# A change to a kernel

A Trainium2 kernel in Tile for eight cores. Each change is traced through the code before it is run; then its result is given, and at the end why.

## The reference

~~~python
import numpy as np
import jax
import jax.numpy as jnp
def _softmax(x, axis=-1):
    return jax.nn.softmax(x, axis=axis)
def _gelu(x):
    return jax.nn.gelu(x, approximate=True)
def _silu(x):
    return jax.nn.silu(x)
def _sigmoid(x):
    return jax.nn.sigmoid(x)
def _layernorm(x, axis=-1, eps=1e-05):
    m = jnp.mean(x, axis=axis, keepdims=True)
    v = jnp.var(x, axis=axis, keepdims=True)
    return (x - m) / jnp.sqrt(v + eps)
def _scatter_add(tgt, idx, src, axis=0):
    return tgt.at[idx].add(src)
def _segment_sum(src, seg, n):
    return jax.ops.segment_sum(src, seg, n)
kernel_name = 'mk_adj_resnorm_d2_adj_r2_95c6bc'
def setup_float32(seed: int=0):
    np.random.seed(seed)
    _w = jnp.asarray
    def _rec_inputs():
        import jax
        import jax.numpy as jnp
        _gk = jax.random.key(0)
        x = -0.0002928 + 1 * jax.random.normal(jax.random.fold_in(_gk, 1), (2048, 512), jnp.float32)
        _a = jax.random.bernoulli(jax.random.fold_in(_gk, 2), 0.00390625, (2048, 2048))
        _a = jnp.logical_or(_a, jnp.swapaxes(_a, -1, -2))
        _a = jnp.logical_or(_a, jnp.eye(2048, dtype=bool))
        _af = _a.astype(jnp.float32)
        adj = _af
        return (x, adj)
    x, adj = _rec_inputs()
    def _L0_gnn_setup():
        import jax, jax.numpy as jnp
        import numpy as np
        N = 2048
        D_IN = 512
        H = 16
        DH = D_IN // H
        ALPHA = 0.2
        MASK_VAL = -65500.0
        key = jax.random.key(0)
        ks = jax.random.split(key, 7)
        x = jax.random.normal(ks[0], (N, D_IN), dtype=jnp.float32)
        adj = jax.random.randint(ks[1], (N, N), 0, 2).astype(jnp.float32)
        s = 1.0 / np.sqrt(D_IN)
        W_seq = jax.random.normal(ks[2], (D_IN, D_IN), dtype=jnp.float32) * s
        a1 = jax.random.normal(ks[3], (DH,), dtype=jnp.float32) / np.sqrt(DH)
        a2 = jax.random.normal(ks[4], (DH,), dtype=jnp.float32) / np.sqrt(DH)
        W_out = jax.random.normal(ks[5], (D_IN, D_IN), dtype=jnp.float32) * s
        b_out = jax.random.normal(ks[6], (D_IN,), dtype=jnp.float32) * 0.01
        return {'x': x, 'adj': adj, 'W_seq': W_seq, 'a1': a1, 'a2': a2, 'W_out': W_out, 'b_out': b_out}
    _L0_gnn_all = _L0_gnn_setup()
    _L0_gnn_in = {k: v for k, v in _L0_gnn_all.items() if k in ('W_seq', 'a1', 'a2', 'W_out', 'b_out')}
    del _L0_gnn_all
    def _L1_gnn_setup():
        import jax, jax.numpy as jnp
        import numpy as np
        N = 4096
        D = 512
        def adjacent_mat(adj):
            adj = adj + jnp.eye(adj.shape[0], dtype=adj.dtype)
            deg = jnp.sum(adj, axis=1)
            dinv = jnp.where(deg > 0, deg ** (-0.5), 0.0).astype(adj.dtype)
            return dinv[:, None] * adj * dinv[None, :]
        key = jax.random.key(0)
        k1, k2 = jax.random.split(key)
        x = jax.random.normal(k1, (N, D), dtype=jnp.float32)
        Coefficient2 = 1e-08 * jnp.ones((N, N), dtype=jnp.float32)
        A = jax.random.uniform(k2, (N, N), dtype=jnp.float32)
        return {'x': x, 'Coefficient2': Coefficient2, 'A': A}
    _L1_gnn_all = _L1_gnn_setup()
    _L1_gnn_in = {k: v for k, v in _L1_gnn_all.items() if k in ()}
    del _L1_gnn_all
    return {'x': x, 'adj': adj, 'L0_gnn_W_seq': _L0_gnn_in['W_seq'], 'L0_gnn_a1': _L0_gnn_in['a1'], 'L0_gnn_a2': _L0_gnn_in['a2'], 'L0_gnn_W_out': _L0_gnn_in['W_out'], 'L0_gnn_b_out': _L0_gnn_in['b_out']}
def reference_float32(x, adj, L0_gnn_W_seq, L0_gnn_a1, L0_gnn_a2, L0_gnn_W_out, L0_gnn_b_out):
    import jax
    import jax.numpy as jnp
    def _L0_gnn_ref(x, adj, W_seq, a1, a2, W_out, b_out):
        import jax, jax.numpy as jnp
        import numpy as np
        N = 2048
        D_IN = 512
        H = 16
        DH = D_IN // H
        ALPHA = 0.2
        MASK_VAL = -65500.0
        seq = (x @ W_seq).reshape(N, H, DH)
        score1 = jnp.einsum('nhd,d->hn', seq, a1)
        score2 = jnp.einsum('nhd,d->hn', seq, a2)
        scores = score1[:, :, None] + score2[:, None, :]
        scores = jax.nn.leaky_relu(scores, negative_slope=ALPHA)
        scores = scores + (1.0 - adj)[None, :, :] * MASK_VAL
        attn = jax.nn.softmax(scores, axis=-1)
        hidden = jnp.einsum('hij,jhd->ihd', attn, seq).reshape(N, D_IN)
        hidden = hidden @ W_out + b_out
        return jax.nn.elu(hidden)
    def _L1_gnn_ref(x, Coefficient2, A):
        import jax, jax.numpy as jnp
        import numpy as np
        N = 4096
        D = 512
        def adjacent_mat(adj):
            adj = adj + jnp.eye(adj.shape[0], dtype=adj.dtype)
            deg = jnp.sum(adj, axis=1)
            dinv = jnp.where(deg > 0, deg ** (-0.5), 0.0).astype(adj.dtype)
            return dinv[:, None] * adj * dinv[None, :]
        A_c = jax.lax.stop_gradient(A)
        adj = adjacent_mat((A_c + A_c.T) * 0.5)
        y = Coefficient2 @ adj
        y = y @ x
        return y
    x = _layernorm(x + _L0_gnn_ref(x, adj, L0_gnn_W_seq, L0_gnn_a1, L0_gnn_a2, L0_gnn_W_out, L0_gnn_b_out), axis=-1)
    x = _layernorm(x + _L1_gnn_ref(x, adj, adj), axis=-1)
    return x
_drawn_inputs = setup_float32
def setup_float32(seed=0):
    import zlib
    import numpy as np
    out = dict(_drawn_inputs(seed))
    spreads = {}
    factors = {}
    for name, (base, spread) in spreads.items():
        noise = np.random.default_rng([zlib.crc32(name.encode()), seed]).standard_normal(out[name].shape)
        drawn = base * np.exp(spread * noise) if base else spread * noise
        out[name] = jnp.asarray(drawn.astype(out[name].dtype))
    for name, factor in factors.items():
        out[name] = (out[name] * factor).astype(out[name].dtype)
    return out
def setup_inputs():
    return {k: jnp.asarray(v).astype(jnp.bfloat16) for k, v in setup_float32(0).items()}
def reference(**inputs):
    out = reference_float32(**{k: v.astype(jnp.float32) for k, v in inputs.items()})
    return jax.tree.map(lambda v: v.astype(jnp.bfloat16), out)
~~~

## The kernel

This version passes the check below.

~~~python
from concourse import mybir
import concourse.bass as bass
from concourse.masks import make_identity
A = mybir.AluOpType
AF = mybir.ActivationFunctionType
BF = mybir.dt.bfloat16
F32 = mybir.dt.float32
AX = mybir.AxisListType
N, D, H, DH = 2048, 512, 16, 32
NI = 256
CLAMP = 40.0
PATTERN = ("CBAA", "CBAB", "CBAA", "CBAB", "CBAA", "CBAB", "CBAC", "CBAA")
def input_shard_spec():
    return {"x": (("core_a", "core_b", "hbm"), None)}
def kernel(tc, ins, outs):
    nc = tc.nc
    x, adj, W, a1, a2, Wo, bo = (ins[k] for k in (
        "x", "adj", "L0_gnn_W_seq", "L0_gnn_a1", "L0_gnn_a2", "L0_gnn_W_out", "L0_gnn_b_out"))
    out = outs[0]
    with (
        tc.sbuf_pool(name="const", bufs=1) as cp,
        tc.sbuf_pool(name="big", bufs=1) as bp,
        tc.sbuf_pool(name="work", bufs=2) as wp,
        tc.sbuf_pool(name="relu", bufs=4) as rp,
        tc.sbuf_pool(name="R", bufs=5) as Rp,
        tc.psum_pool(name="pu", bufs=6) as pu,
        tc.psum_pool(name="pacc", bufs=1) as pacc,
    ):
        pm = pu
        xI = bp.tile([128, 2, 512], BF, name="xI")
        nc.sync.dma_start(out=xI[:], in_=x[:, :].rearrange("(t p) f -> p t f", p=128))
        ab = cp.tile([128, 2, DH], BF, name="ab")
        nc.scalar.dma_start(out=ab[:, 0, :], in_=a1[:].partition_broadcast(128))
        nc.scalar.dma_start(out=ab[:, 1, :], in_=a2[:].partition_broadcast(128))
        Wt = bp.tile([128, 4, 512], BF, name="Wt")
        nc.sync.dma_start(out=Wt[:], in_=W[:, :].rearrange("(t p) f -> p t f", p=128))
        pid = nc.sync.partition_id()
        arow = bp.tile([128, 2, N], BF, name="arow")
        for t in range(2):
            nc.sync.dma_start(out=arow[:, t, :], in_=adj[bass.ds(pid * NI + t * 128, 128), :])
        acl = bp.tile([128, 16, NI], BF, name="acl")
        nc.sync.dma_start(out=acl[:], in_=adj[:, bass.ds(pid * NI, NI)].rearrange("(t p) f -> p t f", p=128))
        ident = cp.tile([128, 128], BF, name="ident")
        make_identity(nc, ident[:])
        ones_bf = cp.tile([128, 128], BF, name="ones_bf")
        nc.vector.memset(ones_bf[:], 1.0)
        mhalf = cp.tile([128, 2], F32, name="mhalf")
        nc.vector.memset(mhalf[:], -0.5)
        Gpad = cp.tile([128, 2, 2, 128], BF, name="Gpad")
        nc.vector.memset(Gpad[:], 0.0)
        nc.vector.memset(Gpad[:].rearrange("p a t (r c) -> p (a t r) c", c=32)[:, :, 4:5], 1.0)
        ohs = cp.tile([128, 5], F32, name="ohs")
        nc.vector.tensor_reduce(out=ohs[:], in_=ident[:].rearrange("p (r c) -> p c r", r=4)[:, 0:5, :], axis=AX.X, op=A.add)
        neg4 = cp.tile([128, 1], F32, name="neg4")
        nc.vector.tensor_scalar(out=neg4[:], in0=ohs[:, 4:5], scalar1=-1.0, scalar2=None, op0=A.mult)
        xT = bp.tile([128, 4, NI], BF, name="xT")
        for kk in range(2):
            pt = pm.tile([128, 2, 256], BF, tag="m")
            for k in range(2):
                for t in range(2):
                    nc.tensor.transpose(pt[:, k, t * 128:(t + 1) * 128], xI[:, t, (2 * kk + k) * 128:(2 * kk + k + 1) * 128], ident[:])
            if kk:
                nc.scalar.copy(xT[:, 2:4, :], pt[:])
            else:
                nc.vector.tensor_copy(xT[:, 0:2, :], pt[:])
        Vown = bp.tile([128, 2, H, DH + 1], BF, name="Vown")
        sc = cp.tile([128, 2, 2, H], F32, name="sc")
        s2c = cp.tile([128, 2, H], F32, name="s2c")
        Fih = cp.tile([128, 2, H], F32, name="Fih")
        GTown = bp.tile([128, NI], BF, name="GTown")
        CT = bp.tile([128, NI], BF, name="CT")
        sq = []
        def scores(a, t):
            pr = wp.tile([128, H, DH], F32, tag="pr", name=f"pr{a}{t}")
            nc.vector.tensor_tensor(out=pr[:], in0=sq[t][:].rearrange("p (h d) -> p h d", h=H),
                                    in1=ab[:, a, :].unsqueeze(1).to_broadcast([128, H, DH]), op=A.mult)
            nc.vector.tensor_reduce(out=sc[:, a, t, :], in_=pr[:], axis=AX.X, op=A.add)
            nc.scalar.activation(Gpad[:, a, t, :].rearrange("p (r c) -> p r c", c=32)[:, :, 0:4],
                                 sc[:, a, t, :].rearrange("p (r q) -> p r q", r=4), AF.Exp, scale=0.8)
        def padT(a, dst):
            pt = pm.tile([128, 256], BF, tag="m", name=f"padT{a}")
            for t in range(2):
                nc.tensor.transpose(pt[:, t * 128:(t + 1) * 128], Gpad[:, a, t, :], ident[:])
            nc.scalar.copy(dst, pt[:])
        for t in range(2):
            ps = pm.tile([128, 512], F32, tag="m", name=f"seq{t}")
            for k in range(4):
                nc.tensor.matmul(ps[:], lhsT=xT[:, k, t * 128:(t + 1) * 128], rhs=Wt[:, k, :], start=(k == 0), stop=(k == 3))
            sq.append(ps)
            scores(1, t)
            nc.vector.tensor_scalar(out=s2c[:, t, :], in0=sc[:, 1, t, :], scalar1=CLAMP, scalar2=-CLAMP, op0=A.min, op1=A.max)
            nc.scalar.activation(Fih[:, t, :], s2c[:, t, :], AF.Exp, scale=0.2)
            nc.vector.tensor_tensor(out=Vown[:, t, :, 0:DH], in0=ps[:].rearrange("p (h d) -> p h d", h=H),
                                    in1=Fih[:, t, :].unsqueeze(2).to_broadcast([128, H, DH]), op=A.mult)
            nc.scalar.copy(Vown[:, t, :, DH], Fih[:, t, :])
        padT(1, GTown[:])
        GT = bp.tile([128, 8, NI], BF, name="GT")
        V = bp.tile([128, 2, 8, H * (DH + 1)], BF, name="V")
        Z = bp.tile([128, 2, 8, 512], BF, name="Z")
        Y = bp.tile([128, 2, 8, 512], BF, name="Y")
        O = bp.tile([128, 2, 8, 512], BF, name="O")
        cc_cm = tc.collective(replica_groups=[list(range(8))], shared_outs=[GT[:], V[:], Z[:], Y[:], O[:]], sems=9)
        with cc_cm as cc:
            sm = cc.sems
            cc.remote_dma_broadcast_einops(GT[:], GTown[:], remote_sem=sm[0], repeat="R p f -> S p R f")
            for t in range(2):
                cc.remote_dma_broadcast_einops(V[:, t], Vown[:, t].rearrange("p h d -> p (h d)"), remote_sem=sm[1 + t], repeat="R p f -> S p R f")
            for t in range(2):
                scores(0, t)
            padT(0, CT[:])
            rhsA = bp.tile([128, 4, NI], BF, name="rhsA")
            for q in range(4):
                rhs_done = nc.vector.tensor_scalar(out=rhsA[:, q, :], in0=CT[:], scalar1=ohs[:, q:q + 1], scalar2=neg4[:], op0=A.mult, op1=A.add)
            adjT = bp.tile([128, 16, NI], BF, name="adjT")
            SumT = bp.tile([128, 16, NI], BF, name="SumT")
            for j4 in range(4):
                pt = pm.tile([128, 4, 256], BF, tag="m", name=f"at{j4}")
                for jj in range(4):
                    for t in range(2):
                        nc.tensor.transpose(pt[:, jj, t * 128:(t + 1) * 128], arow[:, t, (4 * j4 + jj) * 128:(4 * j4 + jj + 1) * 128], ident[:])
                if j4 % 2:
                    nc.vector.tensor_copy(adjT[:, 4 * j4:4 * j4 + 4, :], pt[:])
                else:
                    nc.scalar.copy(adjT[:, 4 * j4:4 * j4 + 4, :], pt[:])
            for j4 in range(4):
                nc.vector.tensor_tensor(out=SumT[:, 4 * j4:4 * j4 + 4, :], in0=acl[:, 4 * j4:4 * j4 + 4, :], in1=adjT[:, 4 * j4:4 * j4 + 4, :], op=A.add)
            cc.wait_inc(sm[0], 16, acquire=[GT[:]])
            for t in range(2):
                cc.wait_inc(sm[1 + t], 16, acquire=[V[:, t]])
            Wot = bp.tile([128, 4, 512], BF, name="Wot")
            brow = cp.tile([1, 512], BF, name="brow")
            for d in (nc.sync.dma_start(out=Wot[:], in_=Wo[:, :].rearrange("(t p) f -> p t f", p=128)),
                      nc.sync.dma_start(out=brow[:], in_=bo[:].unsqueeze(0))):
                tc.add_manual_dep(d.ins, rhs_done.ins.name, mybir.DependencyInfo(mybir.DependencyClass.Sync, mybir.DependencyReason.DATA), reason="late load")
            x1 = bp.tile([128, 2, 512], F32, name="x1")
            zown = bp.tile([128, 2, 512], BF, name="zown")
            dz = bp.tile([128, 2, 512], F32, name="dz")
            yown = bp.tile([128, 2, 512], BF, name="yown")
            oown = bp.tile([128, 2, 512], BF, name="oown")
            def layernorm(dst, src):
                st = wp.tile([128, 6], F32, tag="st")
                nc.vector.bn_stats(out=st[:], in_=src)
                mv = wp.tile([128, 2], F32, tag="mv")
                nc.vector.bn_aggr(out=mv[:], in_=st[:])
                rs = wp.tile([128, 1], F32, tag="rs")
                nc.vector.tensor_scalar(out=rs[:], in0=mv[:, 1:2], scalar1=1e-5, scalar2=None, op0=A.add)
                nc.gpsimd.tensor_tensor(out=rs[:], in0=rs[:], in1=mhalf[:, 0:1], op=A.pow)
                nc.vector.tensor_scalar(out=dst, in0=src, scalar1=mv[:, 0:1], scalar2=rs[:], op0=A.subtract, op1=A.mult)
            steps = [(t, j) for t in range(2) for j in range(16)]
            accs, Rs, rls, banks = {}, {}, {}, {}
            hns = {}
            def rank(s):
                t, j = steps[s]
                tt, c = divmod(j, 8)
                banks[s] = [pu.tile([128, 512], F32, tag="m", name=f"u{s}_{r}") for r in range(4)]
                for r in range(4):
                    nc.tensor.matmul(banks[s][r][:].rearrange("p (q i) -> p q i", q=4),
                                     lhsT=GT[32 * r:32 * r + 32, c, tt * 128:(tt + 1) * 128],
                                     rhs=rhsA[32 * r:32 * r + 32, :, t * 128:(t + 1) * 128], start=True, stop=True)
            def mask_of(s):
                t, j = steps[s]
                tt, c = divmod(j, 8)
                return adjT[:, 2 * c + tt, t * 128:(t + 1) * 128]
            def mask4(s, n=4):
                return mask_of(s).unsqueeze(1).to_broadcast([128, n, 128])
            def slot(s, r):
                tiles = Rs[s]
                return tiles[r][:] if r < 2 else tiles[2][:, 4 * (r - 2):4 * (r - 2) + 4, :]
            def weights(s):
                kinds = PATTERN[s % len(PATTERN)]
                Rs[s] = [Rp.tile([128, 4, 128], BF, tag="R0", name=f"R{s}_0"), Rp.tile([128, 4, 128], BF, tag="R1", name=f"R{s}_1"),
                         Rp.tile([128, 8, 128], BF, tag="R2", name=f"R{s}_2")]
                r0 = rp.tile([128, 4, 128], BF, tag="r0", name=f"rl{s}_0")
                r2 = rp.tile([128, 8, 128], BF, tag="r2", name=f"rl{s}_2")
                rls[s] = [r0[:], None, r2[:, 0:4, :], r2[:, 4:8, :], r2]
                for r in range(4):
                    uv = banks[s][r][:].rearrange("p (q i) -> p q i", q=4)
                    if kinds[r] == "B":
                        nc.vector.scalar_tensor_tensor(out=slot(s, r), in0=uv, scalar=0.0, in1=mask4(s), op0=A.max, op1=A.mult)
                    else:
                        nc.scalar.activation(rls[s][r], uv, AF.Relu)
                        if kinds[r] == "C":
                            nc.gpsimd.tensor_tensor(out=slot(s, r), in0=rls[s][r], in1=mask4(s), op=A.mult)
            def masks(s):
                kinds = PATTERN[s % len(PATTERN)]
                if kinds[2:] == "AA":
                    nc.vector.tensor_tensor(out=Rs[s][2][:], in0=rls[s][4][:], in1=mask4(s, 8), op=A.mult)
                    return
                for r in range(4):
                    if kinds[r] == "A":
                        nc.vector.tensor_tensor(out=slot(s, r), in0=rls[s][r], in1=mask4(s), op=A.mult)
            def attend(s):
                t, j = steps[s]
                tt, c = divmod(j, 8)
                if j == 0:
                    accs[t] = pacc.tile([128, 2, 512], F32, tag="acc", name=f"acc{t}")
                acc = accs[t]
                for k in range(2):
                    nc.tensor.matmul(acc[:, k, 0:264], lhsT=mask_of(s), rhs=V[:, tt, c, k * 264:(k + 1) * 264],
                                     start=(j == 0), stop=False)
                for h in (4, 5, 6, 7, 8, 9, 10, 11, 12, 13, 14, 15, 0, 1, 2, 3):
                    k, hh = divmod(h, 8)
                    nc.tensor.matmul(acc[:, k, hh * 33:hh * 33 + 33], lhsT=slot(s, h // 4)[:, h % 4, :],
                                     rhs=V[:, tt, c, h * 33:h * 33 + 33],
                                     start=False, stop=(j == 15 and h in (15, 3)))
            dinv = cp.tile([128, 2], F32, name="dinv")
            hdinv = cp.tile([128, 2], F32, name="hdinv")
            deg = cp.tile([128, 2], F32, name="deg")
            gpos = cp.tile([128, 2], F32, name="gpos")
            def degrees():
                for t in range(2):
                    ps = pm.tile([128, 1], F32, tag="m")
                    for jt in range(16):
                        nc.tensor.matmul(ps[:], lhsT=SumT[:, jt, t * 128:(t + 1) * 128], rhs=ones_bf[:, 0:1], start=(jt == 0), stop=(jt == 15))
                    nc.vector.tensor_scalar(out=deg[:, t:t + 1], in0=ps[:], scalar1=0.5, scalar2=1.0, op0=A.mult, op1=A.add)
                nc.vector.tensor_scalar(out=gpos[:], in0=deg[:], scalar1=0.0, scalar2=None, op0=A.is_gt)
                nc.vector.tensor_scalar(out=deg[:], in0=deg[:], scalar1=1e-30, scalar2=None, op0=A.max)
                nc.gpsimd.tensor_tensor(out=dinv[:], in0=deg[:], in1=mhalf[:], op=A.pow)
            def degrees2():
                nc.vector.tensor_scalar(out=degs[:, :, 0], in0=gpos[:], scalar1=-1e30, scalar2=1e30, op0=A.mult, op1=A.add)
                nc.vector.tensor_tensor(out=degs[:, :, 0], in0=degs[:, :, 0], in1=deg[:], op=A.max)
                nc.vector.tensor_tensor(out=dinv[:], in0=dinv[:], in1=gpos[:], op=A.mult)
                nc.vector.tensor_scalar(out=hdinv[:], in0=dinv[:], scalar1=0.5, scalar2=None, op0=A.mult)
            hids, hTs, es, pss, accs_sb, mvs, rss = {}, {}, {}, {}, {}, {}, {}
            degs = cp.tile([128, 2, 2], F32, name="degs")
            nc.vector.memset(degs[:], 1.0)
            def evac(t):
                accs_sb[t] = a_sb = wp.tile([128, H, DH + 1], F32, tag="accsb", name=f"accsb{t}")
                for b in range(2):
                    nc.scalar.copy(a_sb[:, 8 * b:8 * b + 8, :], accs[t][:, b, 0:264].rearrange("p (h d) -> p h d", h=8))
            def norm(t):
                rec = wp.tile([128, H], F32, tag="rec")
                hids[t] = hid = wp.tile([128, H, DH], BF, tag="hid", name=f"hid{t}")
                if t in accs_sb:
                    nc.vector.reciprocal(rec[:], accs_sb[t][:, :, DH])
                    nc.vector.tensor_tensor(out=hid[:], in0=accs_sb[t][:, :, 0:DH], in1=rec[:].unsqueeze(2).to_broadcast([128, H, DH]), op=A.mult)
                    return
                for b in range(2):
                    av = accs[t][:, b, 0:264].rearrange("p (h d) -> p h d", h=8)
                    nc.vector.reciprocal(rec[:, 8 * b:8 * b + 8], av[:, :, DH])
                    nc.vector.tensor_tensor(out=hid[:, 8 * b:8 * b + 8, :], in0=av[:, :, 0:DH],
                                            in1=rec[:, 8 * b:8 * b + 8].unsqueeze(2).to_broadcast([128, 8, DH]), op=A.mult)
            def bias(t):
                pss[t] = ps = pm.tile([128, 512], F32, tag="m", name=f"wo{t}")
                nc.tensor.matmul(ps[:], lhsT=ones_bf[0:1, :], rhs=brow[:], start=True, stop=False)
            def hidT(t):
                hTs[t] = hT = wp.tile([128, 4, 128], BF, tag="hT", name=f"hT{t}")
                hv = hids[t][:].rearrange("p h d -> p (h d)")
                for b in range(2):
                    pt = pm.tile([128, 2, 128], BF, tag="m", name=f"ht{t}{b}")
                    for d in range(2):
                        nc.tensor.transpose(pt[:, d, :], hv[:, (2 * b + d) * 128:(2 * b + d + 1) * 128], ident[:])
                    nc.scalar.copy(hT[:, 2 * b:2 * b + 2, :], pt[:])
            def wout(t):
                ps = pss[t]
                for dt in range(4):
                    nc.tensor.matmul(ps[:], lhsT=hTs[t][:, dt, :], rhs=Wot[:, dt, :], start=False, stop=(dt == 3))
                es[t] = e = wp.tile([128, 512], F32, tag="e", name=f"e{t}")
                nc.scalar.activation(e[:], ps[:], AF.Exp)
            def resid(t):
                e, ps = es[t], pss[t]
                nc.vector.scalar_tensor_tensor(out=e[:], in0=e[:], scalar=1.0, in1=xI[:, t, :], op0=A.min, op1=A.add)
                nc.vector.scalar_tensor_tensor(out=e[:], in0=ps[:], scalar=0.0, in1=e[:], op0=A.max, op1=A.add)
                st = wp.tile([128, 6], F32, tag="st")
                nc.vector.bn_stats(out=st[:], in_=e[:])
                mvs[t] = mv = wp.tile([128, 2], F32, tag="mv", name=f"mv{t}")
                nc.vector.bn_aggr(out=mv[:], in_=st[:])
                rss[t] = rs = wp.tile([128, 2], F32, tag="rs2", name=f"rs2_{t}")
                nc.vector.tensor_scalar(out=rs[:], in0=degs[:, t, :], scalar1=mv[:, 1:2], scalar2=None, op0=A.mult)
                nc.vector.scalar_tensor_tensor(out=rs[:], in0=degs[:, t, :], scalar=1e-5, in1=rs[:], op0=A.mult, op1=A.add)
                nc.gpsimd.tensor_tensor(out=rs[:], in0=rs[:], in1=mhalf[:], op=A.pow)
            def send_z(t):
                e, mv, rs = es[t], mvs[t], rss[t]
                nc.vector.tensor_scalar(out=zown[:, t, :], in0=e[:], scalar1=mv[:, 0:1], scalar2=rs[:, 0:1], op0=A.subtract, op1=A.mult)
                cc.remote_dma_broadcast_einops(Z[:, t], zown[:, t, :], remote_sem=sm[3 + t], repeat="R p f -> S p R f")
            def keep_x1(t):
                e, mv, rs = es[t], mvs[t], rss[t]
                nc.vector.tensor_scalar(out=x1[:, t, :], in0=e[:], scalar1=mv[:, 0:1], scalar2=rs[:, 1:2], op0=A.subtract, op1=A.mult)
                nc.vector.tensor_scalar(out=dz[:, t, :], in0=zown[:, t, :], scalar1=dinv[:, t:t + 1], scalar2=None, op0=A.mult)
            ET = mybir.EngineType
            LAG = 3
            with tc.manual_schedule(engines={ET.PE, ET.DVE, ET.Activation, ET.Pool}):
                for s in range(32 + LAG):
                    if s < 32:
                        rank(s)
                    if s >= LAG:
                        attend(s - LAG)
                    if s < 32:
                        weights(s)
                    if 1 <= s < 33:
                        masks(s - 1)
                    if s == 6:
                        degrees()
                    if s == 9:
                        degrees2()
                    if s == 15 + LAG:
                        evac(0)
                    if s == 16 + LAG:
                        norm(0)
                    if s == 17 + LAG:
                        bias(0)
                        hidT(0)
                    if s == 18 + LAG:
                        wout(0)
                    if s == 19 + LAG:
                        resid(0)
                    if s == 21 + LAG:
                        send_z(0)
                    if s == 23 + LAG:
                        keep_x1(0)
                bias(1)
                norm(1)
                hidT(1)
                wout(1)
                resid(1)
                send_z(1)
                keep_x1(1)
                def propagate(pss, lhs, src, tt):
                    for t in range(2):
                        for r in range(8):
                            nc.tensor.matmul(pss[t][:], lhsT=lhs[:, 2 * r + tt, t * 128:(t + 1) * 128], rhs=src[:, tt, r, :],
                                             start=(tt == 0 and r == 0), stop=(tt == 1 and r == 7))
                ps = [pm.tile([128, 512], F32, tag="m", name=f"y1_{t}") for t in range(2)]
                for tt in range(2):
                    cc.wait_inc(sm[3 + tt], 16, acquire=[Z[:, tt]])
                    propagate(ps, SumT, Z, tt)
                for t in range(2):
                    nc.vector.scalar_tensor_tensor(out=yown[:, t, :], in0=ps[t][:], scalar=hdinv[:, t:t + 1], in1=dz[:, t, :], op0=A.mult, op1=A.add)
                    cc.remote_dma_broadcast_einops(Y[:, t], yown[:, t, :], remote_sem=sm[5 + t], repeat="R p f -> S p R f")
                ps = [pm.tile([128, 512], F32, tag="m", name=f"y2_{t}") for t in range(2)]
                for tt in range(2):
                    cc.wait_inc(sm[5 + tt], 16, acquire=[Y[:, tt]])
                    propagate(ps, adjT, Y, tt)
                for t in range(2):
                    e = wp.tile([128, 512], F32, tag="e", name=f"f{t}")
                    nc.vector.tensor_tensor(out=e[:], in0=ps[t][:], in1=x1[:, t, :], op=A.add)
                    layernorm(oown[:, t, :], e[:])
                    cc.remote_dma_broadcast_einops(O[:, t], oown[:, t, :], remote_sem=sm[7 + t], repeat="R p f -> S p R f")
            for t in range(2):
                cc.wait_inc(sm[7 + t], 16, acquire=[O[:, t]])
        ov = out[:, :].rearrange("(r t p) f -> t p r f", t=2, p=128)
        for t in range(2):
            nc.sync.dma_start(out=ov[t], in_=O[:, t])
~~~

## The check

Each version is built for the chip and then run in the instruction-level simulator with its race detector on. The run must end, and the outputs must be finite and agree with the reference within bounds. A version can fail by a data race, a semaphore race, a deadlock, NaN or inf, wrong values, a read of memory that it has not written, or a refusal by the build. The simulator fills memory that was never written with NaN and refuses most reads of bytes that still belong to an earlier tile. Tile gives a tile its slot at its first write; tiles of one tag take their slots in the order in which the code first writes them, while other ready work may be reordered; a deadlock over slots is found when the kernel is built. The race detector takes semaphore waits and drains, with what follows from them, as order. Queue order serves between TensorE's matmuls and transposes, except in the row-tile case below; on another engine it does not order a compute instruction's write after an earlier compute instruction's read, whatever the distance. It also counts as data races, when nothing orders them, two engines on one PSUM bank and 32-partition quadrant, reads included; two matmuls from different row tiles of one tiling mode into one bank and quadrant; and two Pool instructions in which different Q7 cores both read or both write the same 16 partitions, the cores being counted from each operand's start partition. A wait on an engine's compute instruction covers its earlier compute instructions. Most reads of SBUF or PSUM bytes last written under another tensor's name are refused, padding included.

## Change 1, to the kernel above

~~~diff
--- before.py
+++ after.py
@@ -9,6 +9,8 @@
 N, D, H, DH = 2048, 512, 16, 32
 NI = 256
 CLAMP = 40.0
+LIMIT = 40.0
+VW = H * (DH + 1)
 PATTERN = ("CBAA", "CBAB", "CBAA", "CBAB", "CBAA", "CBAB", "CBAC", "CBAA")
 def input_shard_spec():
     return {"x": (("core_a", "core_b", "hbm"), None)}
@@ -23,6 +25,7 @@
         tc.sbuf_pool(name="work", bufs=2) as wp,
         tc.sbuf_pool(name="relu", bufs=4) as rp,
         tc.sbuf_pool(name="R", bufs=5) as Rp,
+        tc.sbuf_pool(name="exact", bufs=1) as xp,
         tc.psum_pool(name="pu", bufs=6) as pu,
         tc.psum_pool(name="pacc", bufs=1) as pacc,
     ):
@@ -63,8 +66,9 @@
                 nc.scalar.copy(xT[:, 2:4, :], pt[:])
             else:
                 nc.vector.tensor_copy(xT[:, 0:2, :], pt[:])
-        Vown = bp.tile([128, 2, H, DH + 1], BF, name="Vown")
-        sc = cp.tile([128, 2, 2, H], F32, name="sc")
+        Vown = bp.tile([128, 2, VW + 2 * H], BF, name="Vown")
+        s1 = cp.tile([128, 2, H], F32, name="s1")
+        sc = {0: [s1[:, t, :] for t in range(2)], 1: [Vown[:, t, VW:].bitcast(F32) for t in range(2)]}
         s2c = cp.tile([128, 2, H], F32, name="s2c")
         Fih = cp.tile([128, 2, H], F32, name="Fih")
         GTown = bp.tile([128, NI], BF, name="GTown")
@@ -74,9 +78,9 @@
             pr = wp.tile([128, H, DH], F32, tag="pr", name=f"pr{a}{t}")
             nc.vector.tensor_tensor(out=pr[:], in0=sq[t][:].rearrange("p (h d) -> p h d", h=H),
                                     in1=ab[:, a, :].unsqueeze(1).to_broadcast([128, H, DH]), op=A.mult)
-            nc.vector.tensor_reduce(out=sc[:, a, t, :], in_=pr[:], axis=AX.X, op=A.add)
+            nc.vector.tensor_reduce(out=sc[a][t], in_=pr[:], axis=AX.X, op=A.add)
             nc.scalar.activation(Gpad[:, a, t, :].rearrange("p (r c) -> p r c", c=32)[:, :, 0:4],
-                                 sc[:, a, t, :].rearrange("p (r q) -> p r q", r=4), AF.Exp, scale=0.8)
+                                 sc[a][t].rearrange("p (r q) -> p r q", r=4), AF.Exp, scale=0.8)
         def padT(a, dst):
             pt = pm.tile([128, 256], BF, tag="m", name=f"padT{a}")
             for t in range(2):
@@ -88,14 +92,15 @@
                 nc.tensor.matmul(ps[:], lhsT=xT[:, k, t * 128:(t + 1) * 128], rhs=Wt[:, k, :], start=(k == 0), stop=(k == 3))
             sq.append(ps)
             scores(1, t)
-            nc.vector.tensor_scalar(out=s2c[:, t, :], in0=sc[:, 1, t, :], scalar1=CLAMP, scalar2=-CLAMP, op0=A.min, op1=A.max)
+            nc.vector.tensor_scalar(out=s2c[:, t, :], in0=sc[1][t], scalar1=CLAMP, scalar2=-CLAMP, op0=A.min, op1=A.max)
             nc.scalar.activation(Fih[:, t, :], s2c[:, t, :], AF.Exp, scale=0.2)
-            nc.vector.tensor_tensor(out=Vown[:, t, :, 0:DH], in0=ps[:].rearrange("p (h d) -> p h d", h=H),
+            Vh = Vown[:, t, 0:VW].rearrange("p (h d) -> p h d", h=H)
+            nc.vector.tensor_tensor(out=Vh[:, :, 0:DH], in0=ps[:].rearrange("p (h d) -> p h d", h=H),
                                     in1=Fih[:, t, :].unsqueeze(2).to_broadcast([128, H, DH]), op=A.mult)
-            nc.scalar.copy(Vown[:, t, :, DH], Fih[:, t, :])
+            nc.scalar.copy(Vh[:, :, DH], Fih[:, t, :])
         padT(1, GTown[:])
         GT = bp.tile([128, 8, NI], BF, name="GT")
-        V = bp.tile([128, 2, 8, H * (DH + 1)], BF, name="V")
+        V = bp.tile([128, 2, 8, VW + 2 * H], BF, name="V")
         Z = bp.tile([128, 2, 8, 512], BF, name="Z")
         Y = bp.tile([128, 2, 8, 512], BF, name="Y")
         O = bp.tile([128, 2, 8, 512], BF, name="O")
@@ -104,7 +109,7 @@
             sm = cc.sems
             cc.remote_dma_broadcast_einops(GT[:], GTown[:], remote_sem=sm[0], repeat="R p f -> S p R f")
             for t in range(2):
-                cc.remote_dma_broadcast_einops(V[:, t], Vown[:, t].rearrange("p h d -> p (h d)"), remote_sem=sm[1 + t], repeat="R p f -> S p R f")
+                cc.remote_dma_broadcast_einops(V[:, t], Vown[:, t], remote_sem=sm[1 + t], repeat="R p f -> S p R f")
             for t in range(2):
                 scores(0, t)
             padT(0, CT[:])
@@ -221,6 +226,17 @@
                 nc.vector.tensor_tensor(out=degs[:, :, 0], in0=degs[:, :, 0], in1=deg[:], op=A.max)
                 nc.vector.tensor_tensor(out=dinv[:], in0=dinv[:], in1=gpos[:], op=A.mult)
                 nc.vector.tensor_scalar(out=hdinv[:], in0=dinv[:], scalar1=0.5, scalar2=None, op0=A.mult)
+            okc = cp.tile([1, 1], mybir.dt.int32, name="okc")
+            def guard():
+                big = wp.tile([128, 2], F32, tag="big")
+                nc.vector.tensor_reduce(out=big[:, 0:1], in_=V[:, :, :, VW:].bitcast(F32), axis=AX.XYZ, op=A.max, apply_absolute_value=True)
+                nc.vector.tensor_reduce(out=big[:, 1:2], in_=s1[:], axis=AX.XY, op=A.max, apply_absolute_value=True)
+                ok = wp.tile([128, 2], BF, tag="ok")
+                nc.vector.tensor_scalar(out=ok[:], in0=big[:], scalar1=LIMIT, scalar2=None, op0=A.is_le)
+                ps = pm.tile([1, 1], F32, tag="m", name="okps")
+                for k in range(2):
+                    nc.tensor.matmul(ps[:], lhsT=ok[:, k:k + 1], rhs=ones_bf[:, 0:1], start=(k == 0), stop=(k == 1))
+                nc.vector.tensor_copy(okc[:], ps[:])
             hids, hTs, es, pss, accs_sb, mvs, rss = {}, {}, {}, {}, {}, {}, {}
             degs = cp.tile([128, 2, 2], F32, name="degs")
             nc.vector.memset(degs[:], 1.0)
@@ -228,15 +244,53 @@
                 accs_sb[t] = a_sb = wp.tile([128, H, DH + 1], F32, tag="accsb", name=f"accsb{t}")
                 for b in range(2):
                     nc.scalar.copy(a_sb[:, 8 * b:8 * b + 8, :], accs[t][:, b, 0:264].rearrange("p (h d) -> p h d", h=8))
-            def norm(t):
+            def exact(t):
+                acc = accs[1]
+                id32 = xp.tile([128, 128], F32, name=f"id32{t}", tag="id32")
+                nc.vector.tensor_copy(id32[:], ident[:])
+                off = xp.tile([128, N], BF, name=f"off{t}", tag="off")
+                nc.vector.tensor_scalar(out=off[:], in0=arow[:, t, :], scalar1=-1.0, scalar2=None, op0=A.add)
+                for h in range(H):
+                    u = xp.tile([128, N], F32, name=f"xu{t}{h}", tag="xu")
+                    f = xp.tile([128, N], F32, name=f"xf{t}{h}", tag="xf")
+                    for q in range(4):
+                        ps = pm.tile([128, 512], F32, tag="m", name=f"xs{t}{h}{q}")
+                        for k in range(4):
+                            c, tt = divmod(4 * q + k, 2)
+                            nc.tensor.matmul(ps[:, k * 128:(k + 1) * 128],
+                                             lhsT=V[:, tt, c, VW + 2 * h:VW + 2 * h + 2].bitcast(F32).to_broadcast([128, 128]), rhs=id32[:],
+                                             start=True, stop=True)
+                        cols = slice(q * 512, (q + 1) * 512)
+                        nc.vector.tensor_scalar(out=u[:, cols], in0=ps[:], scalar1=s1[:, t, h:h + 1], scalar2=None, op0=A.add)
+                        nc.vector.tensor_scalar(out=f[:, cols], in0=ps[:], scalar1=CLAMP, scalar2=-CLAMP, op0=A.min, op1=A.max)
+                    nc.vector.scalar_tensor_tensor(out=u[:], in0=u[:], scalar=0.2, in1=u[:], op0=A.mult, op1=A.max)
+                    nc.vector.scalar_tensor_tensor(out=u[:], in0=off[:], scalar=65500.0, in1=u[:], op0=A.mult, op1=A.add)
+                    mx = wp.tile([128, 1], F32, tag="xm", name=f"xm{t}{h}")
+                    nc.vector.tensor_reduce(out=mx[:], in_=u[:], axis=AX.X, op=A.max)
+                    nc.vector.tensor_scalar(out=u[:], in0=u[:], scalar1=mx[:], scalar2=None, op0=A.subtract)
+                    nc.vector.scalar_tensor_tensor(out=u[:], in0=f[:], scalar=-0.2, in1=u[:], op0=A.mult, op1=A.add)
+                    w = [Rp.tile([128, 8, 128], BF, tag="R2", name=f"xw{t}{h}{b}") for b in range(2)]
+                    for b in range(2):
+                        nc.scalar.activation(w[b][:].rearrange("p k i -> p (k i)"), u[:, b * 1024:(b + 1) * 1024], AF.Exp)
+                    for q in range(4):
+                        pt = pm.tile([128, 4, 128], BF, tag="m", name=f"xt{t}{h}{q}")
+                        for k in range(4):
+                            nc.tensor.transpose(pt[:, k, :], w[q // 2][:, 4 * (q % 2) + k, :], ident[:])
+                        wT = Rp.tile([128, 4, 128], BF, tag="R0", name=f"xwT{t}{h}{q}")
+                        nc.vector.tensor_copy(wT[:], pt[:])
+                        for k in range(4):
+                            c, tt = divmod(4 * q + k, 2)
+                            nc.tensor.matmul(acc[:, h // 8, (h % 8) * 33:(h % 8) * 33 + 33], lhsT=wT[:, k, :],
+                                             rhs=V[:, tt, c, h * 33:h * 33 + 33], start=(q == 0 and k == 0), stop=(q == 3 and k == 3))
+            def norm(t, psum=False):
                 rec = wp.tile([128, H], F32, tag="rec")
                 hids[t] = hid = wp.tile([128, H, DH], BF, tag="hid", name=f"hid{t}")
-                if t in accs_sb:
+                if not psum:
                     nc.vector.reciprocal(rec[:], accs_sb[t][:, :, DH])
                     nc.vector.tensor_tensor(out=hid[:], in0=accs_sb[t][:, :, 0:DH], in1=rec[:].unsqueeze(2).to_broadcast([128, H, DH]), op=A.mult)
                     return
                 for b in range(2):
-                    av = accs[t][:, b, 0:264].rearrange("p (h d) -> p h d", h=8)
+                    av = accs[1][:, b, 0:264].rearrange("p (h d) -> p h d", h=8)
                     nc.vector.reciprocal(rec[:, 8 * b:8 * b + 8], av[:, :, DH])
                     nc.vector.tensor_tensor(out=hid[:, 8 * b:8 * b + 8, :], in0=av[:, :, 0:DH],
                                             in1=rec[:, 8 * b:8 * b + 8].unsqueeze(2).to_broadcast([128, 8, DH]), op=A.mult)
@@ -269,9 +323,10 @@
                 nc.vector.tensor_scalar(out=rs[:], in0=degs[:, t, :], scalar1=mv[:, 1:2], scalar2=None, op0=A.mult)
                 nc.vector.scalar_tensor_tensor(out=rs[:], in0=degs[:, t, :], scalar=1e-5, in1=rs[:], op0=A.mult, op1=A.add)
                 nc.gpsimd.tensor_tensor(out=rs[:], in0=rs[:], in1=mhalf[:], op=A.pow)
-            def send_z(t):
+            def make_z(t):
                 e, mv, rs = es[t], mvs[t], rss[t]
                 nc.vector.tensor_scalar(out=zown[:, t, :], in0=e[:], scalar1=mv[:, 0:1], scalar2=rs[:, 0:1], op0=A.subtract, op1=A.mult)
+            def send_z(t):
                 cc.remote_dma_broadcast_einops(Z[:, t], zown[:, t, :], remote_sem=sm[3 + t], repeat="R p f -> S p R f")
             def keep_x1(t):
                 e, mv, rs = es[t], mvs[t], rss[t]
@@ -304,15 +359,31 @@
                         wout(0)
                     if s == 19 + LAG:
                         resid(0)
+                    if s == 12:
+                        guard()
                     if s == 21 + LAG:
-                        send_z(0)
+                        make_z(0)
                     if s == 23 + LAG:
                         keep_x1(0)
+            okv = nc.values_load(okc[0:1, 0:1], min_val=0, max_val=256)
+            with tc.If(okv < 256):
+                exact(0)
+                norm(0, True)
+                bias(0)
+                hidT(0)
+                wout(0)
+                resid(0)
+                make_z(0)
+                keep_x1(0)
+                exact(1)
+            with tc.manual_schedule(engines={ET.PE, ET.DVE, ET.Activation, ET.Pool}):
+                send_z(0)
                 bias(1)
-                norm(1)
+                norm(1, True)
                 hidT(1)
                 wout(1)
                 resid(1)
+                make_z(1)
                 send_z(1)
                 keep_x1(1)
                 def propagate(pss, lhs, src, tt):
~~~

### Trace

**Step 1, the hunks.** (a) `LIMIT`, and `VW = 16 * 33 = 528`. (b) Pool `exact`, bufs 1, with tags `id32`, `off`, `xu`, `xf`. (c) `Vown` goes to [128, 2, 560]; `sc` becomes a dict: `s1` for a=0, and for a=1 an F32 view of the tail of `Vown`. (d) `scores` and the clamp use `sc[a][t]`; V values go through `Vh`; `V` goes to [128, 2, 8, 560]; the broadcast carries the tail too. (e) `guard()` at s=12: two DVE reduces, a compare, one PSUM tile of tag `m`, and `okc`. (f) `exact(t)`, and `norm(t, psum)` reading `accs[1]`. (g) `send_z` is split into `make_z` and `send_z`. (h) The manual schedule is cut in two, with `values_load` and `tc.If(okv < 256)` between.

**Step 2, SBUF space, in bytes per partition.**
- const: 128+256+256+32+1024+32+32+128+128+128+1024+4·32 (`dinv`, `hdinv`, `deg`, `gpos`)+32+32 = 3360.
- big: xI 2048, Wt 4096, arow 8192, acl 8192, xT 2048, Vown 2240, GTown and CT 1024, GT 4096, V 2·8·560·2 = 17920, Z/Y/O 49152, rhsA 2048, adjT and SumT 16384, Wot 4096, x1 4096, zown 2048, dz 4096, yown and oown 4096: total 135872.
- work, two buffers each: pr 2048, accsb 2112, rec 64, hid 1024, hT 1024, e 2048, and st, mv, rs, rs2, big, ok, xm at 32 each = 8544; times two, 17088.
- relu: 4·(1024+2048) = 12288. R: 5·4096 = 20480.
- exact: 512+4096+8192+8192 = 20992.

The sum is 210080. The Trainium skill's SBUF page gives about 208 KiB usable. That leaves about 2,700 bytes; any scratch of `make_identity` or of the collective is not printed. On printed lines it fits.

**Step 3, the F32 tail inside a BF16 tile.** `Vown[:, t, VW:].bitcast(F32)` starts at byte 1056 for t=0 and 1120+1056 = 2176 for t=1; both are multiples of 4, as the SBUF page's element alignment requires. 32 BF16 elements become 16 F32, matching the reduce of `pr` over d. In `V`, row stride is 1120 bytes, so every tail start is a multiple of 4.

Who writes the tail before the broadcast? `scores(1, t)` writes elements 528..559. `Vh[:, :, 0:DH]` and `Vh[:, :, DH]` write 0..527. All 560 are written under the name `Vown`, for both t. Destination `V[:, t]` is [128, 8, 560] and the source [128, 560], so shapes agree. `attend` slices `k * 264` and `h * 33` within 0..527, unchanged.

The low half of an F32 score, seen as BF16, can be a NaN pattern. Does anything compute on it as BF16? Its readers are `guard` and `exact`, both with `bitcast(F32)`; `attend` stops at 527. Only the remote copy handles the tail as BF16. Whether a finiteness check looks at bytes under a copy is not printed, so this stays a residual risk.

**Step 4, scores for a=0.** `scores(0, t)` writes `s1[:, t, :]` for t=0 and 1 after the broadcast is issued; it does not touch `Vown`, so no write races the send's read. `guard` reads all of `s1` after both.

**Step 5, guard at s=12.** First reduce: input [128, 2, 8, 16], axes XYZ, output `big[:, 0:1]`; second: [128, 2, 16] with XY into `big[:, 1:2]`. Both columns are written before `is_le`. Both halves of `V` have been acquired through `sm[1]` and `sm[2]`. The matmuls: lhsT [128,1] BF16, rhs [128,1] BF16, output [1,1] F32, k=0 with start, k=1 with stop. Each adds 128 when all scores are within 40, hence 256 exactly. `tensor_copy` puts 256 into int32 `okc`; DVE reads PSUM and writes SBUF, which is legal. With seq entries near unit variance and a1, a2 of norm near 1, scores are a few units at most, far from 40.

Slots of tag `m`: by s=12 `rank(12)` holds four of six and `weights(12)` stands in code before the guard, so its readers are queued ahead. `okps` takes a later slot and frees it at the copy. `rank(13)` then asks for four whose readers all precede it. Is there a PE–DVE cycle? PE waits for `ok`; DVE's earlier work needs only `rank(12)` and earlier PE work. No cycle. A reused bank that saw row-tiled `rank` writes is handed over through its ACT or DVE reader, and later through the `okps` copy, so no two row tiles meet in a bank unordered.

**Step 6, the branch value.** `values_load(okc[0:1, 0:1], min_val=0, max_val=256)`: 256 is inside the bounds. `okv < 256` is false on all eight cores. There is no send or `wait_inc` inside the branch, so even cores that disagreed would exchange the same number of messages. `okc` is written by DVE and its read is a tracked access to a tile.

**Step 7, the branch body as built.** It must build though it is skipped.
- `lhsT=...bitcast(F32).to_broadcast([128, 128])` against F32 `id32`: both operands F32, output 128 columns of one 512-column bank. Each k is a closed single group, so a later start costs nothing.
- Accumulation into `acc`: head h finishes all 16 matmuls before head h+1 starts in the same bank. The PSUM page says start clears bits, not data, so finished heads survive.
- Slots: `xu`, `xf` have one slot, and head h's last readers (`Exp`, the `f` step) need nothing of head h+1. Tag `m` goes xs0..3, xt0..3 in code order, each freed by DVE. Two `R2` of five, `R0` of five. No slot cycle.
- `wo0` stays open across two `ht` tiles: three of six.

Names such as `e0` and `hid0` are created a second time. Is that refused? The printed lines already create several unnamed tiles from the same variable (`pt`, `st`), but explicit repeats are new; the builder's rule is not printed.

**Step 8, state crossing the branch.** After it, `send_z(0)` reads `zown[:, 0]`, written by `make_z(0)` at s=24. `dz` and `x1` for t=0 are written at s=26. `es[0]`, `mvs[0]`, `rss[0]` are rebound to branch-only tiles; are they read later on the skipped path? The second schedule uses index 1 for `bias`, `norm`, `hidT`, `wout`, `resid`, `make_z`, `keep_x1`. `propagate` gets a fresh `ps`. No branch-only tile is read outside.

`norm(1, True)` reads `accs[1]`, last written by `attend(31)` at s=34, as before. `norm(0)` takes `accs_sb[0]` from `evac(0)` at s=18, read at s=19. Closed.

**Step 9, messages.** Sends on `sm[3]` and `sm[4]` remain one per t, and each wait is still for 16. Only the issue of `send_z(0)` moves later, ahead of its wait. `V` waits are unchanged in count. No semaphore gains a second source.

**Step 10, weighing.** No printed line gives a fault on the path run: counts, alignment, slots and data carried over the branch all hold. What is left is unseen behaviour: repeated explicit names, about 2,700 bytes of space, and BF16 NaN patterns in copied tail bytes. The riskiest new access is the F32 tail read in `guard`, closed by `nc.vector.tensor_reduce(out=sc[a][t], ...)` writing it before the send and by `cc.wait_inc(sm[1 + t], 16, acquire=[V[:, t]])`. The forecast is a pass, with a build refusal the likeliest alternative.

Verdict before the run: it passes the check (chance of passing: 74 in 100).

### Result

The version produced NaN or inf.

~~~text
concourse.bass_interp.WorkerFailure: Worker process crashed during simulation: 2 (exit code 1), 3 (exit code 1), 4 (exit code 1)
Worker 2 raised bass_rust.NonfiniteError: Vown_161 has 9 nan elements, 0.01255580357142857%
(The other workers' errors are in this exception's `raised`, and on stderr.)
~~~

## Trying a fix

Step 3 named this risk. `Vown_161` is `Vown`; 9 elements at 0.01255580357142857% make 71680 = 128·560, one `Vown[:, t]` slice of the `V` send, read as BF16. The send needs F32 views: the scores stay whole and each BF16 pair takes its exponent from a finite value.

~~~diff
--- before.py
+++ after.py
@@ -110,5 +110,5 @@
             cc.remote_dma_broadcast_einops(GT[:], GTown[:], remote_sem=sm[0], repeat="R p f -> S p R f")
             for t in range(2):
-                cc.remote_dma_broadcast_einops(V[:, t], Vown[:, t], remote_sem=sm[1 + t], repeat="R p f -> S p R f")
+                cc.remote_dma_broadcast_einops(V[:, t].bitcast(F32), Vown[:, t].bitcast(F32), remote_sem=sm[1 + t], repeat="R p f -> S p R f")
             for t in range(2):
                 scores(0, t)
~~~

The same bytes travel, now as 280 F32 elements per row, all finite; 528 and 560 are even, so no score is split. Counts of 16, space and `acquire=[V[:, t]]` stay as they are. The new risk is that the broadcast refuses a bitcast view of a shared buffer. The failing version was already built, so what the first fault may hide is a runtime fault around `values_load` or the branch. Chance of passing: 80 in 100.

The patched version passed the check.

The run confirms that the F32 view of the send passes the finiteness check and is accepted for `V`. It was not run on a chip. The same bytes reach the same columns, so the patch only quiets the check; it gives up no printed part of the change. No other printed send carries scores. The run does not show that `exact` computes correctly if its branch is taken.

## Why change 1 failed

The simulator judges an operand finite by the dtype of the view it is read through, even in a copy. The message and the repair together show this: both tiles are still declared `BF`, and only the views at the send changed. The original kernel kept its scores in the F32 tile `sc`, which was never sent.

The fault is one of the check alone, and the bytes would arrive on a chip as they do here: the DMA page calls the default operation a memcpy, and `guard` and `exact` read the tail back as F32 (not run).

The trace in hindsight. Step 3 saw the pattern and left it a "residual risk" because the check on a copy "is not printed". Its forecast of a pass rested on a copy not being inspected. The check lists NaN or inf as a failure without limiting it to the outputs. The step's list of readers also left out the `Exp` in `scores` and the clamp, which read the tail of `Vown` as F32 and do no harm.

The missing step was a count. A slice holds 128 · 16 = 2048 low halves, and a BF16 has eight exponent bits, all ones in about one pattern of 256. That gives about eight bad values, so the pattern was close to certain on every core and not a rare event.

Step 10 then ranked a build refusal as the likeliest alternative. It also called the F32 tail read in `guard` the riskiest new access, when that was the broadcast's BF16 read of the same tail. The patched version keeps the repeated names of step 7 and the space sum of step 2, so neither was a fault.

To carry over. When F32 words are packed into a BF16 tile that is copied or sent as BF16, expect about one low half in 256 to have exponent bits that are all ones. This simulator judges a copied operand by the dtype it is read through, so such a send needs a view in which every element is finite, or an integer one.
